# Shared-expert branch of the fused ViT tower: the first token-tile pairs move into the drain trips of the attention and routing pipeline

A Trainium2 kernel in raw Bass, reviewed for correctness before it was run.

## The reference

~~~python
import numpy as np
import jax
import jax.numpy as jnp
def _softmax(x, axis=-1):
    return jax.nn.softmax(x, axis=axis)
def _gelu(x):
    return jax.nn.gelu(x, approximate=True)
def _silu(x):
    return jax.nn.silu(x)
def _sigmoid(x):
    return jax.nn.sigmoid(x)
def _layernorm(x, axis=-1, eps=1e-05):
    m = jnp.mean(x, axis=axis, keepdims=True)
    v = jnp.var(x, axis=axis, keepdims=True)
    return (x - m) / jnp.sqrt(v + eps)
def _scatter_add(tgt, idx, src, axis=0):
    return tgt.at[idx].add(src)
def _segment_sum(src, seg, n):
    return jax.ops.segment_sum(src, seg, n)
kernel_name = 'mk_vit_tower_d1_tok_img512_r4_a38f97'
def setup_inputs(seed: int=0):
    np.random.seed(seed)
    _w = jnp.asarray
    def _rec_inputs():
        import jax
        import jax.numpy as jnp
        _rk = jax.random.key(seed)
        x = 7.57192e-06 + 1.00007 * jax.random.normal(jax.random.fold_in(_rk, 1), (128, 64, 64, 3), jnp.float32)
        return x
    x = _rec_inputs()
    def _L0_tok_setup():
        import jax, jax.numpy as jnp
        import numpy as np
        B, H, W, C = (64, 224, 224, 3)
        P, D = (16, 128)
        LN_EPS = 0.001
        def _shift4(x):
            pad = lambda a, spec: jnp.pad(a, spec)
            right = pad(x[:, :, :-1, :], ((0, 0), (0, 0), (1, 0), (0, 0)))
            left = pad(x[:, :, 1:, :], ((0, 0), (0, 0), (0, 1), (0, 0)))
            down = pad(x[:, :-1, :, :], ((0, 0), (1, 0), (0, 0), (0, 0)))
            up = pad(x[:, 1:, :, :], ((0, 0), (0, 1), (0, 0), (0, 0)))
            return [right, left, down, up]
        key = jax.random.key(seed)
        k0, k1, k2 = jax.random.split(key, 3)
        x = jax.random.normal(k0, (B, H, W, C), jnp.float32)
        conv_w = jax.random.normal(k1, (P, P, 5 * C, D), jnp.float32) * 0.02
        conv_b = jnp.zeros((D,), jnp.float32)
        gamma = jnp.ones((D,), jnp.float32)
        beta = jnp.zeros((D,), jnp.float32)
        dense_w = jax.random.normal(k2, (D, D), jnp.float32) * 0.02
        dense_b = jnp.zeros((D,), jnp.float32)
        return {'x': x, 'conv_w': conv_w, 'conv_b': conv_b, 'gamma': gamma, 'beta': beta, 'dense_w': dense_w, 'dense_b': dense_b}
    _L0_tok_all = _L0_tok_setup()
    _L0_tok_in = {k: v for k, v in _L0_tok_all.items() if k in ('conv_w', 'conv_b', 'gamma', 'beta', 'dense_w', 'dense_b')}
    del _L0_tok_all
    def _L0_attn_setup():
        import jax, jax.numpy as jnp
        import numpy as np
        import math
        HEADS = 8
        key = jax.random.key(seed)
        ks = jax.random.split(key, 9)
        B, T, E = (2, 512, 128)
        s = 1.0 / math.sqrt(E)
        return {'x': jax.random.normal(ks[0], (B, T, E), jnp.float32), 'wq': jax.random.normal(ks[1], (E, E), jnp.float32) * s, 'bq': jax.random.normal(ks[2], (E,), jnp.float32) * s, 'wk': jax.random.normal(ks[3], (E, E), jnp.float32) * s, 'bk': jax.random.normal(ks[4], (E,), jnp.float32) * s, 'wv': jax.random.normal(ks[5], (E, E), jnp.float32) * s, 'bv': jax.random.normal(ks[6], (E,), jnp.float32) * s, 'wg': jax.random.normal(ks[7], (E, E), jnp.float32) * s, 'bg': jax.random.normal(ks[8], (E,), jnp.float32) * s}
    _L0_attn_all = _L0_attn_setup()
    _L0_attn_in = {k: v for k, v in _L0_attn_all.items() if k in ('wq', 'bq', 'wk', 'bk', 'wv', 'bv', 'wg', 'bg')}
    del _L0_attn_all
    def _L0_ffn_setup():
        import jax, jax.numpy as jnp
        import numpy as np
        E = 64
        K = 2
        D = 128
        H = 64
        NSH = 2
        ROUTE_SCALE = 2.5
        CAP = 256
        STD = 0.02
        key = jax.random.key(seed)
        ks = jax.random.split(key, 8)
        x = jax.random.normal(ks[0], (4, 512, D), dtype=jnp.float32)
        gate_w = jax.random.normal(ks[1], (E, D), dtype=jnp.float32) * STD
        w1 = jax.random.normal(ks[2], (E, D, H), dtype=jnp.float32) * STD
        w3 = jax.random.normal(ks[3], (E, D, H), dtype=jnp.float32) * STD
        w2 = jax.random.normal(ks[4], (E, H, D), dtype=jnp.float32) * STD
        sw1 = jax.random.normal(ks[5], (D, H * NSH), dtype=jnp.float32) * STD
        sw3 = jax.random.normal(ks[6], (D, H * NSH), dtype=jnp.float32) * STD
        sw2 = jax.random.normal(ks[7], (H * NSH, D), dtype=jnp.float32) * STD
        return {'x': x, 'gate_w': gate_w, 'w1': w1, 'w3': w3, 'w2': w2, 'sw1': sw1, 'sw3': sw3, 'sw2': sw2}
    _L0_ffn_all = _L0_ffn_setup()
    _L0_ffn_in = {k: v for k, v in _L0_ffn_all.items() if k in ('gate_w', 'w1', 'w3', 'w2', 'sw1', 'sw3', 'sw2')}
    del _L0_ffn_all
    return {'x': x, 'L0_tok_conv_w': _L0_tok_in['conv_w'], 'L0_tok_conv_b': _L0_tok_in['conv_b'], 'L0_tok_gamma': _L0_tok_in['gamma'], 'L0_tok_beta': _L0_tok_in['beta'], 'L0_tok_dense_w': _L0_tok_in['dense_w'], 'L0_tok_dense_b': _L0_tok_in['dense_b'], 'L0_attn_wq': _L0_attn_in['wq'], 'L0_attn_bq': _L0_attn_in['bq'], 'L0_attn_wk': _L0_attn_in['wk'], 'L0_attn_bk': _L0_attn_in['bk'], 'L0_attn_wv': _L0_attn_in['wv'], 'L0_attn_bv': _L0_attn_in['bv'], 'L0_attn_wg': _L0_attn_in['wg'], 'L0_attn_bg': _L0_attn_in['bg'], 'L0_ffn_gate_w': _L0_ffn_in['gate_w'], 'L0_ffn_w1': _L0_ffn_in['w1'], 'L0_ffn_w3': _L0_ffn_in['w3'], 'L0_ffn_w2': _L0_ffn_in['w2'], 'L0_ffn_sw1': _L0_ffn_in['sw1'], 'L0_ffn_sw3': _L0_ffn_in['sw3'], 'L0_ffn_sw2': _L0_ffn_in['sw2']}
def reference(x, L0_tok_conv_w, L0_tok_conv_b, L0_tok_gamma, L0_tok_beta, L0_tok_dense_w, L0_tok_dense_b, L0_attn_wq, L0_attn_bq, L0_attn_wk, L0_attn_bk, L0_attn_wv, L0_attn_bv, L0_attn_wg, L0_attn_bg, L0_ffn_gate_w, L0_ffn_w1, L0_ffn_w3, L0_ffn_w2, L0_ffn_sw1, L0_ffn_sw3, L0_ffn_sw2):
    import jax
    import jax.numpy as jnp
    def _L0_tok_ref(x, conv_w, conv_b, gamma, beta, dense_w, dense_b):
        import jax, jax.numpy as jnp
        import numpy as np
        B, H, W, C = (64, 224, 224, 3)
        P, D = (16, 128)
        LN_EPS = 0.001
        def _shift4(x):
            pad = lambda a, spec: jnp.pad(a, spec)
            right = pad(x[:, :, :-1, :], ((0, 0), (0, 0), (1, 0), (0, 0)))
            left = pad(x[:, :, 1:, :], ((0, 0), (0, 0), (0, 1), (0, 0)))
            down = pad(x[:, :-1, :, :], ((0, 0), (1, 0), (0, 0), (0, 0)))
            up = pad(x[:, 1:, :, :], ((0, 0), (0, 1), (0, 0), (0, 0)))
            return [right, left, down, up]
        xs = jnp.concatenate([x, *_shift4(x)], axis=-1)
        y = jax.lax.conv_general_dilated(xs, conv_w, window_strides=(P, P), padding='VALID', dimension_numbers=('NHWC', 'HWIO', 'NHWC')) + conv_b
        y = y.reshape(y.shape[0], -1, D)
        mu = jnp.mean(y, axis=-1, keepdims=True)
        var = jnp.mean(jnp.square(y - mu), axis=-1, keepdims=True)
        y = (y - mu) * jax.lax.rsqrt(var + LN_EPS) * gamma + beta
        return y @ dense_w + dense_b
    def _L0_attn_ref(x, wq, bq, wk, bk, wv, bv, wg, bg):
        import jax, jax.numpy as jnp
        import numpy as np
        import math
        HEADS = 8
        B, T, E = x.shape
        H = HEADS
        D = E // H
        gammas = 1.0 - 2.0 ** (-5.0 - jnp.arange(H, dtype=jnp.float32))
        q = (x @ wq.T + bq).reshape(B, T, H, D)
        k = (x @ wk.T + bk).reshape(B, T, H, D)
        v = (x @ wv.T + bv).reshape(B, T, H, D)
        idx = jnp.arange(T)
        rel = idx[None, :] - idx[:, None]
        decay = jnp.where(rel[None] >= 0, gammas[:, None, None] ** rel[None].astype(jnp.float32), 0.0)
        scores = jnp.einsum('bihd,bjhd->bhij', q, k) / math.sqrt(D)
        scores = scores * decay[None]
        out = jnp.einsum('bhij,bjhd->bihd', scores, v).reshape(B, T, E)
        gate = jax.nn.silu(x @ wg.T + bg)
        return gate * out
    def _L0_ffn_ref(x, gate_w, w1, w3, w2, sw1, sw3, sw2):
        import jax, jax.numpy as jnp
        import numpy as np
        E = 64
        K = 2
        D = 128
        H = 64
        NSH = 2
        ROUTE_SCALE = 2.5
        CAP = 256
        STD = 0.02
        bs, slen, d = x.shape
        xf = x.reshape(-1, d)
        logits = xf @ gate_w.T
        scores = jax.nn.sigmoid(logits.astype(jnp.float32))
        top_scores, top_idx = jax.lax.top_k(scores, K)
        top_scores = top_scores / (top_scores.sum(-1, keepdims=True) + 1e-20)
        top_scores = top_scores * ROUTE_SCALE
        flat_e = top_idx.reshape(-1)
        x_pairs = jnp.repeat(xf, K, axis=0)
        oh = jax.nn.one_hot(flat_e, E, dtype=jnp.int32)
        pos = jnp.take_along_axis(jnp.cumsum(oh, axis=0), flat_e[:, None], axis=1)[:, 0] - 1
        buf = jnp.zeros((E, CAP, d), dtype=xf.dtype).at[flat_e, pos].set(x_pairs, mode='drop')
        h = jax.nn.silu(jnp.einsum('ecd,edh->ech', buf, w1)) * jnp.einsum('ecd,edh->ech', buf, w3)
        y = jnp.einsum('ech,ehd->ecd', h, w2)
        valid = (pos < CAP)[:, None]
        y_pairs = jnp.where(valid, y[flat_e, jnp.minimum(pos, CAP - 1)], 0.0)
        routed = (y_pairs.reshape(-1, K, d) * top_scores[..., None].astype(xf.dtype)).sum(axis=1)
        shared = jax.nn.silu(xf @ sw1) * (xf @ sw3) @ sw2
        return (shared + routed).reshape(bs, slen, d)
    h = _L0_tok_ref(x, L0_tok_conv_w, L0_tok_conv_b, L0_tok_gamma, L0_tok_beta, L0_tok_dense_w, L0_tok_dense_b)
    h = h + _L0_attn_ref(_layernorm(h, axis=-1), L0_attn_wq, L0_attn_bq, L0_attn_wk, L0_attn_bk, L0_attn_wv, L0_attn_bv, L0_attn_wg, L0_attn_bg)
    h = h + _L0_ffn_ref(_layernorm(h, axis=-1), L0_ffn_gate_w, L0_ffn_w1, L0_ffn_w3, L0_ffn_w2, L0_ffn_sw1, L0_ffn_sw3, L0_ffn_sw2)
    return h
_drawn_inputs = setup_inputs
def setup_inputs(seed=0):
    import zlib
    import numpy as np
    out = dict(_drawn_inputs(seed))
    spreads = {'L0_tok_conv_b': (0.0, 0.1),
     'L0_tok_gamma': (1.0, 0.2),
     'L0_tok_beta': (0.0, 0.1),
     'L0_tok_dense_b': (0.0, 0.1)}
    factors = {'L0_ffn_gate_w': 8.0,
     'L0_ffn_w1': 8.0,
     'L0_ffn_w3': 8.0,
     'L0_ffn_w2': 8.0,
     'L0_ffn_sw1': 8.0,
     'L0_ffn_sw3': 8.0,
     'L0_ffn_sw2': 8.0}
    for name, (base, spread) in spreads.items():
        noise = np.random.default_rng([zlib.crc32(name.encode()), seed]).standard_normal(out[name].shape)
        drawn = base * np.exp(spread * noise) if base else spread * noise
        out[name] = jnp.asarray(drawn.astype(out[name].dtype))
    for name, factor in factors.items():
        out[name] = (out[name] * factor).astype(out[name].dtype)
    return out
~~~

## The kernel before

This version passed the check below.

Parts that the change does not touch are left out, as marked.

~~~python
from contextlib import ExitStack
import numpy as np
import concourse.bass as bass
from concourse import mybir
F32 = mybir.dt.float32
BF16 = mybir.dt.bfloat16
I32 = mybir.dt.int32
U32 = mybir.dt.uint32
ALU = mybir.AluOpType
ACT = mybir.ActivationFunctionType
AX = mybir.AxisListType
P = 128
IMAGES, SIDE, CH = 128, 64, 3
PATCH = 16
GRID = SIDE // PATCH
T = GRID * GRID
TOKENS = IMAGES * T
NT = TOKENS // P
TG = 4
NG = NT // TG
GN = TG * P
TS = 2
NS = NT // TS
GB = IMAGES // NG
KP = PATCH * PATCH * CH
NCH = KP // P
NL = 3
HC = NCH // NL
EDGE = PATCH * CH
HEADS = 8
HD = P // HEADS
QM = 4
BP = 32
TB = 64
NTB = P // TB
AVC = QM * TB
NE = 64
TOPK = 2
CAP = 256
HID = 64
BLK = 128
EG = 4
NEG = NE // EG
NOV = 32
NWL = 4
WEX = NE // NWL
LN_TOK, LN = 1e-3, 1e-5
ROUTE_SCALE = 2.5
SLOTS = NE * CAP + NOV * BLK
DROP = SLOTS
ROWS = SLOTS + P
# ... lines 52 to 70 left out
NC_DECAY = HEADS * TB
NC_CONST = 3 * P + 2 * NE + QM + NC_DECAY
def tower(nc, xp, xe, wp, we, sq, w13, w2, vecs, rows, cst, out):
    ctx = ExitStack()
    with ctx:
        def sb(name, shape, dt=F32):
            return ctx.enter_context(nc.sbuf_tensor(name, shape, dt))
        def sem(name):
            return ctx.enter_context(nc.semaphore(name))
        buf = nc.dram_tensor("expert_rows", (ROWS, P), F32, kind="Internal").ap()
        C = sb("C", [P, NC_CONST])
# ... lines 82 to 88 left out
        V = sb("V", [P, 5])
        conv_b, gamma, beta, bq, bk = (V[:, n:n + 1] for n in range(5))
        R = sb("R", [P, 3 * P])
        vg_bias, dense_bias = R[:, 0:2 * P], R[:, 2 * P:3 * P]
        SQ = sb("SQ", [P, 8 * P + NE])
# ... lines 94 to 96 left out
        EW = sb("EW", [P, 2, NE, P])
        late_half = EW[:, 1].rearrange("p e n -> p (e n)")
        WP = late_half[:, 0:NCH * 5 * P].rearrange("p (l s c d) -> p l s c d", l=NL, s=5, c=HC)
        W = sb("W", [P, NCH, P])
        WE = sb("WE", [2 * EDGE, 2, P])
        gdw = sb("gdw", [P, P])
        WD = sb("WD", [P, P])
# ... lines 104 to 112 left out
        FILLR = 16
        fill = late_half[:, NCH * 5 * P:NCH * 5 * P + FILLR * P].rearrange("p (r d) -> p r d", r=FILLR)
        XR = 8
        X = sb("X", [P, 2, NCH, GN])
        XE = sb("XE", [2 * EDGE, 2, 2, GN])
# ... lines 118 to 121 left out
        EPS, VE = sb("EPS", [P, 3]), sb("VE", [P, 3])
        stats = sb("stats", [P, 3, 6])
        MV = sb("MV", [P, 2, 3, 2])
        RS = sb("RS", [P, 2, 3])
        NM = sb("NM", [P, 2, 3])
# ... lines 127 to 130 left out
        ST = sb("ST", [P, 2, HEADS, TB])
# ... lines 132 to 137 left out
        OH = sb("OH", [P, 4, TOPK, NE], BF16)
# ... lines 139 to 146 left out
        NW = 6
        NY = 4
# ... lines 149 to 170 left out
        bank = [ctx.enter_context(nc.psum_tensor(f"bank{n}", [P, 512], F32)) for n in range(5)]
        S = ctx.enter_context(nc.psum_tensor("scores", [P, 2, 512], F32))
        bank += [S[:, 0], S[:, 1], ctx.enter_context(nc.psum_tensor("bank7", [P, 512], F32))]
        CONV, A, TR, QK, VG, S0, S1, O = bank
        XT = A, S1
        GU = bank[2:4]
        Y = bank[4:6]
        SH1, SH3 = CONV[:, 0:TS * P], CONV[:, TS * P:2 * TS * P]
        c_in, decay_in, v_in, r_in, sq_in, we_in = (sem(n) for n in (
            "c_in", "decay_in", "v_in", "r_in", "sq_in", "we_in"))
        wp_in = [sem(f"wp_in{n}") for n in range(NL)]
        x_in = [[sem(f"x_in{n}_{part}") for part in range(NL + 1)] for n in range(2)]
        filled_tile, filled = sem("filled_tile"), sem("filled")
        spare_filled, drop_filled = sem("spare_filled"), sem("drop_filled")
        ones_set = sem("ones_set")
        w_ready, wd_in_ready, wd_ps, wd_ready, cvec_ready, bqm_ready, before_ready = (sem(n) for n in (
            "w_ready", "wd_in_ready", "wd_ps", "wd_ready", "cvec_ready", "bqm_ready", "before_ready"))
        conv_ps, yT_ready = sem("conv_ps"), sem("yT_ready")
        y_ps, ystat, h_ready, hstat, rs_ready, nm_ready, bvg_ready = (sem(n) for n in (
            "y_ps", "ystat", "h_ready", "hstat", "rs_ready", "nm_ready", "bvg_ready"))
        xn_ready, turned, xT_ready = sem("xn_ready"), sem("turned"), sem("xT_ready")
        qk_ps, vg_ps, qk_ready, vg_ready, g_ready = (sem(n) for n in (
            "qk_ps", "vg_ps", "qk_ready", "vg_ready", "g_ready"))
        s_ps, st_ready, av_ps, av_read, h2stat, h2_ready = (sem(n) for n in (
            "s_ps", "st_ready", "av_ps", "av_read", "h2stat", "h2_ready"))
        xf_ready, lg_ps, th_ready, oh_ready = (sem(n) for n in (
            "xf_ready", "lg_ps", "th_ready", "oh_ready"))
        acc_ready, pos_ps, pos_read, slot_ready = (sem(n) for n in (
            "acc_ready", "pos_ps", "pos_read", "slot_ready"))
        sent = [sem(f"sent{n}") for n in range(XR)]
        dve_step, pool_step = sem("dve_step"), sem("pool_step")
        count_ps, list_ready = sem("count_ps"), sem("list_ready")
        xb_in = [sem(f"xb_in{n}") for n in range(NW + 1)]
        w13_in, w2_in = [sem(f"w13_in{n}") for n in range(NWL)], [sem(f"w2_in{n}") for n in range(NWL)]
        ow_in = sem("ow_in")
        xbT_ps, xbT_ready, gu_ps, gs_ready, hT_ready, ey_ps, ys_ready = (sem(n) for n in (
            "xbT_ps", "xbT_ready", "gu_ps", "gs_ready", "hT_ready", "ey_ps", "ys_ready"))
        put, put_over, put_late = [sem(f"put{n}") for n in range(NY)], sem("put_over"), sem("put_late")
        sh_ps, shg_ready, shT_ready, so_ps, so_ready = (sem(n) for n in (
            "sh_ps", "shg_ready", "shT_ready", "so_ps", "so_ready"))
        pr_in = [sem(f"pr_in{n}") for n in range(NS)]
        fin_ready, stored = sem("fin_ready"), sem("stored")
        block = ctx.enter_context(nc.Block())
        NB = NEG + 1
        OVER = NEG - NY
        def group(i):
            return i if i < OVER else i - 1
        def loaded(i):
            return (NW, EG) if i == OVER else (group(i) % NW, group(i) // NW + 1)
        def run_before(g):
            return g + 1 if g < OVER else g + 2
        def stores(i):
            return len(range(i % NY, min(i, OVER), NY))
        MORE = NOV // EG - 1
        LAST = NT + 5
        FIRST2, LAST2 = 1, NT + 3
        def turns(i):
            return min(max(i - FIRST2 + 1, 0), LAST2 - FIRST2 + 1)
        FILLS = NE * CAP // P // FILLR
        SPARES = NOV * BLK // P // FILLR
        PACE = 6
        assert FILLS * FILLR * P == NE * CAP and SPARES * FILLR * P == NOV * BLK
        def first_blocks(g):
            return buf[g * EG * CAP:(g + 1) * EG * CAP].rearrange("(e s) w -> s e w", e=EG)[0:BLK]
        @block.sync
        def _(sp):
            def load_group(g):
                if g >= 2:
                    sp.wait_ge(conv_ps, g - 1)
                for n in range(NL):
                    if g == 0:
                        sp.dma_start(WP[:, n], wp[n]).then_inc(wp_in[n], 16)
                    sp.dma_start(X[:, g % 2, n * HC:(n + 1) * HC], xp[g, :, n * HC:(n + 1) * HC]
                                 ).then_inc(x_in[g % 2][n], 16)
                sp.dma_start(XE[:, g % 2], xe[g]).then_inc(x_in[g % 2][NL], 16)
            load_group(0)
            sp.dma_start(WE[:, :, :], we.rearrange("(c k) d -> k c d", k=2 * EDGE)).then_inc(we_in, 16)
            sp.dma_start(V[:, :], vecs).then_inc(v_in, 16)
            sp.dma_start(SQ[:, :], sq).then_inc(sq_in, 16)
            sp.dma_start(C[:, 0:NC_CONST - NC_DECAY], cst[:, 0:NC_CONST - NC_DECAY]).then_inc(c_in, 16)
            sp.dma_start(R[:, :], rows.partition_broadcast(P)).then_inc(r_in, 16)
            load_group(1)
            sp.dma_start(decay, cst[:, NC_CONST - NC_DECAY:]).then_inc(decay_in, 16)
            sp.wait_ge(filled_tile, 1)
            sp.dma_start(buf[SLOTS:ROWS], fill[:, 0]).then_inc(drop_filled, 16)
            main = buf[0:NE * CAP].rearrange("(p r) w -> p r w", p=P)
            spare = buf[NE * CAP:SLOTS].rearrange("(p r) w -> p r w", p=P)
            for n in range(FILLS):
                if n == 3:
                    load_group(2)
                sp.dma_start(main[:, n * FILLR:(n + 1) * FILLR], fill[:, :, :]).then_inc(filled, 16)
            load_group(3)
            for n in range(SPARES):
                sp.wait_ge(y_ps, PACE + n)
                sp.dma_start(spare[:, n * FILLR:(n + 1) * FILLR], fill[:, :, :]).then_inc(spare_filled, 16)
            def load_weights():
                for n in range(NWL):
                    c = slice(n * WEX, (n + 1) * WEX)
                    sp.wait_ge(y_ps, PACE + SPARES + n)
                    sp.dma_start(EW[:, 0, c], w13[c].rearrange("e d n -> d e n")).then_inc(w13_in[n], 16)
                sp.wait_ge(w_ready, NL)
                sp.wait_ge(filled, 16 * FILLS)
# ... lines 273 to 318 left out
            ov = out.rearrange("(t p) d -> p t d", p=P)
            for p in range(NS):
                sp.wait_ge(fin_ready, p + 1)
                sp.dma_start(ov[:, p * TS:(p + 1) * TS], h[:, p * TS:(p + 1) * TS]).then_inc(stored, 16)
            sp.wait_ge(stored, 16 * NS)
        @block.tensor
        def _(pe):
# ... lines 326 to 396 left out
            def places(t):
                pe.wait_ge(oh_ready, t + 1)
                if t == 0:
                    pe.wait_ge(before_ready, 1)
                    pe.wait_ge(ones_set, 1)
                pe.wait_ge(acc_ready, t + 1)
                if t >= 1:
                    pe.wait_ge(pos_read, t)
                for k in range(TOPK):
                    nc.tensor.matmul(O[:, 0:NE], before[:, :], OH[:, t % 4, k], start=(k == 0), stop=False)
                nc.tensor.matmul(O[:, 0:NE], ones[:, :], acc[:, t % 3], start=False, stop=True).then_inc(pos_ps, 1)
            def logits(t):
                pe.wait_ge(xT_ready, turns(t + 4))
                nc.tensor.matmul(TR[:, 0:NE], x2T[:, t], gw, start=True, stop=True).then_inc(lg_ps, 1)
            def shared_up(p):
                pe.wait_ge(xT_ready, turns(TS * (p + 1) + 3))
                if p == 0:
                    pe.wait_ge(yT_ready, NG)
                else:
                    pe.wait_ge(so_ready, p)
                x = x2T[:, p * TS:(p + 1) * TS].rearrange("p t n -> p (t n)")
                nc.tensor.matmul(SH1, s1, x, start=True, stop=True)
                nc.tensor.matmul(SH3, s3, x, start=True, stop=True).then_inc(sh_ps, 1)
            def shared_down(p):
                pe.wait_ge(shT_ready, p + 1)
                for n in range(TS):
                    mm = nc.tensor.matmul(SH1[:, n * P:(n + 1) * P], shT[:, n], s2, start=True, stop=True)
                mm.then_inc(so_ps, 1)
            for j in range(NCH + 2):
                conv(0, j)
            pe.wait_ge(c_in, 16)
            pe.wait_ge(sq_in, 16)
            pe.wait_ge(wd_in_ready, 1)
            nc.tensor.matmul(QK[:, 0:P], center, gdw[:, :], start=True, stop=True)
            nc.tensor.matmul(VG[:, 0:P], betab[:, :], dw, start=True, stop=True).then_inc(wd_ps, 1)
            pe.wait_ge(wd_ready, 1)
            pe.wait_ge(cvec_ready, 1)
            def conv_step(i, n):
                g, j = (i + 1) // TG + 1, 2 * ((i + 1) % TG) + n
                if i == 0:
                    conv(g, n)
                if g < NG:
                    conv(g, j)
            embed(0)
            for i in range(LAST):
                conv_step(i, 0)
                if 0 <= i - 3 < NT:
                    attend(i - 3)
                if i + 1 < NT:
                    embed(i + 1)
                if 0 <= i - 5 < NT:
                    places(i - 5)
                if 0 <= i - 2 < NT:
                    scores(i - 2)
                if FIRST2 <= i <= LAST2:
                    turn(i)
                conv_step(i, 1)
                if 0 <= i - 4 < NT:
                    logits(i - 4)
                if 0 <= i - 1 < NT:
                    project(i - 1)
            pe.wait_ge(acc_ready, NT + 1)
            pe.wait_ge(pos_read, NT)
            nc.tensor.matmul(O[:, 0:NE], ones[:, :], acc[:, NT % 3], start=True, stop=True).then_inc(count_ps, 1)
            def turn_rows(q, u, v=0, first=False, back=2):
                if not first:
                    pe.wait_ge(xbT_ready, q - back + 1)
                for e in range(EG):
                    mm = nc.tensor.transpose(XT[u][:, e * BLK:(e + 1) * BLK], xb[:, v, e], ident)
                mm.then_inc(xbT_ps, 1)
            def gate_up(q, u, w, first=False, back=2):
                if not first:
                    pe.wait_ge(hT_ready, q - back + 1)
                pe.wait_ge(xbT_ready, q + 1)
                for e in range(EG):
                    mm = nc.tensor.matmul(GU[u][:, e * BLK:(e + 1) * BLK], w[:, e], xbT[:, u, e],
                                          start=True, stop=True)
                mm.then_inc(gu_ps, 1)
            def down(q, u, w, first=False, back=2):
                if not first:
                    pe.wait_ge(ys_ready, q - back + 1)
                pe.wait_ge(hT_ready, q + 1)
                for e in range(EG):
                    mm = nc.tensor.matmul(Y[u][:, e * P:(e + 1) * P], hT[HID:P, u, e], w[HID:P, e],
                                          start=True, stop=True)
                mm.then_inc(ey_ps, 1)
            for i in range(NB + 2):
                if i < NB:
                    v, uses = loaded(i)
                    pe.wait_ge(xb_in[v], 16 * uses)
                    turn_rows(i, i % 2, v, first=i < 2)
                if 0 <= i - 1 < NB:
                    q = i - 1
                    if q == OVER:
                        pe.wait_ge(ow_in, 32 * EG)
                        gate_up(q, q % 2, w13o)
                    else:
                        g = group(q)
                        pe.wait_ge(w13_in[g * EG // WEX], 16)
                        gate_up(q, q % 2, EW[:, 0, g * EG:(g + 1) * EG], first=q < 2)
                if 0 <= i - 2 < NB:
                    q = i - 2
                    if q == OVER:
                        down(q, q % 2, w2o)
                    else:
                        g = group(q)
                        pe.wait_ge(w2_in[g * EG // WEX], 16)
                        down(q, q % 2, EW[:, 1, g * EG:(g + 1) * EG], first=q < 2)
            for p in range(NS):
                shared_up(p)
                shared_down(p)
            more = pe.value_load(ovn[0:1, 0:1], min_val=0, max_val=NOV // EG - 1)
            for n in range(MORE):
                with pe.If(more > n):
                    pe.wait_ge(xb_in[NW], 16 * EG * (n + 2))
                    pe.wait_ge(ow_in, 32 * EG * (n + 2))
                    turn_rows(n + NB, 0, NW, back=1)
                    gate_up(n + NB, 0, w13o, back=1)
                    down(n + NB, 0, w2o, back=1)
        @block.scalar
        def _(act):
            def evac_y(g):
                act.wait_ge(conv_ps, g + 1)
                if g == 0:
                    act.wait_ge(v_in, 16)
                if g >= 2:
                    act.wait_ge(y_ps, TG * (g - 1))
                nc.scalar.activation(yT[:, g % 2].rearrange("d (b p) -> d b p", p=T),
                                     CONV[:, :].rearrange("d (p b) -> d b p", p=T),
                                     ACT.Identity, bias=conv_b).then_inc(yT_ready, 1)
            def evac_turned(i):
                act.wait_ge(turned, turns(i))
                a, f = 0 <= i - 1 < NT, 0 <= i - 4 < NT
                if a and i - 3 >= 0:
                    act.wait_ge(vg_ps, i - 2)
                if a and f:
                    first, second = i - 4, NT + (i - 1) % 2
                    out, src = xT[:, first:second + 1:second - first], TR[:, 0:2 * P].rearrange("p (k n) -> p k n", k=2)
                elif a:
                    out, src = xnT[:, (i - 1) % 2], TR[:, P:2 * P]
                else:
                    out, src = x2T[:, i - 4], TR[:, 0:P]
                nc.scalar.activation(out, src, ACT.Copy).then_inc(xT_ready, 1)
            def norm_h(t):
                act.wait_ge(nm_ready, t + 2)
                if t >= 2:
                    act.wait_ge(turned, turns(t - 1))
                b = (t + 1) % 2
                nc.scalar.activation(xn[:, t % 2], h[:, t], ACT.Identity, bias=NM[:, b, 1:2], scale=RS[:, b, 1:2]
                                     ).then_inc(xn_ready, 1)
            def norm_h2(t):
                act.wait_ge(nm_ready, t + 5)
                if t >= XR:
                    act.wait_ge(sent[t % XR], 16 * TOPK * (t // XR))
                    act.wait_ge(turned, turns(t - XR + 4))
                b = t % 2
                nc.scalar.activation(xrow[:, t % XR], h[:, t], ACT.Identity, bias=NM[:, b, 2:3], scale=RS[:, b, 2:3]
                                     ).then_inc(xf_ready, 1)
            def evac_qk(t):
                act.wait_ge(qk_ps, t + 1)
                if t == 0:
                    act.wait_ge(bqm_ready, 1)
                if t >= 2:
                    act.wait_ge(s_ps, t - 1)
                for m in range(QM):
                    nc.scalar.activation(qm[:, t % 2, m], QK[:, 0:P], ACT.Identity,
                                         bias=bqm[:, m:m + 1], scale=head[:, m:m + 1])
                nc.scalar.activation(kT[:, t % 2], QK[:, P:2 * P], ACT.Identity, bias=bk).then_inc(qk_ready, 1)
            def evac_vg(t):
                act.wait_ge(vg_ps, t + 1)
                if t >= 4:
                    act.wait_ge(av_ps, t - 3)
                    act.wait_ge(av_read, t - 3)
                nc.scalar.activation(vg[:, t % 4, 0:P], VG[:, 0:P], ACT.Copy).then_inc(vg_ready, 1)
                nc.scalar.activation(vg[:, t % 4, P:2 * P], VG[:, P:2 * P], ACT.Silu).then_inc(g_ready, 1)
            def tanhs(t):
                act.wait_ge(lg_ps, t + 1)
                if t >= 2:
                    act.wait_ge(oh_ready, t - 1)
                nc.scalar.activation(th[:, t % 2], TR[:, 0:NE], ACT.Tanh, scale=0.5).then_inc(th_ready, 1)
            def shared_gate(p):
                act.wait_ge(sh_ps, p + 1)
                if p >= 1:
                    act.wait_ge(shT_ready, p)
                nc.scalar.activation(shg[:, :], SH1, ACT.Silu).then_inc(shg_ready, 1)
            evac_y(0)
            act.wait_ge(wd_ps, 1)
            nc.scalar.activation(WD[:, :], QK[:, 0:P], ACT.Copy).then_inc(wd_ready, 1)
            for i in range(LAST):
                if 0 <= i - 4 < NT:
                    norm_h2(i - 4)
                if 0 <= i - 1 < NT:
                    norm_h(i - 1)
                if FIRST2 <= i <= LAST2:
                    evac_turned(i)
                if 0 <= i - 4 < NT:
                    tanhs(i - 4)
                if i % TG == 2 and i // TG + 1 < NG:
                    evac_y(i // TG + 1)
                if 0 <= i - 1 < NT:
                    evac_qk(i - 1)
                    evac_vg(i - 1)
            def evac_rows(q, u, v=0, first=False, back=2):
                act.wait_ge(xbT_ps, q + 1)
                if not first:
                    act.wait_ge(gu_ps, q - back + 1)
                nc.scalar.activation(xbT[:, u].rearrange("p e s -> p (e s)"), XT[u][:, :], ACT.Copy
                                     ).then_inc(xbT_ready, 1)
            def gate(q, u, v=0, first=False, back=2):
                act.wait_ge(gu_ps, q + 1)
                if not first:
                    act.wait_ge(hT_ready, q - back + 1)
                nc.scalar.activation(gs[HID:P, u], GU[u][0:HID, :], ACT.Silu).then_inc(gs_ready, 1)
            for i in range(NB + 1):
                if i < NB:
                    evac_rows(i, i % 2, first=i < 2)
                if 0 <= i - 1 < NB:
                    gate(i - 1, (i - 1) % 2, first=i - 1 < 2)
            for p in range(NS):
                shared_gate(p)
            more = act.value_load(ovn[0:1, 0:1], min_val=0, max_val=NOV // EG - 1)
            for n in range(MORE):
                with act.If(more > n):
                    evac_rows(n + NB, 0, back=1)
                    gate(n + NB, 0, back=1)
        @block.vector
        def _(dve):
            steps = [0]
            def own(ins):
                steps[0] += 1
                ins.then_inc(dve_step, 1)
                dve.wait_ge(dve_step, steps[0])
            for n in range(NL):
                dve.wait_ge(wp_in[n], 16)
                c = slice(n * HC, (n + 1) * HC)
                own(nc.vector.tensor_tensor(W[:, c], WP[:, n, 0], WP[:, n, 1], ALU.add))
                for s in range(2, 5):
                    ins = nc.vector.tensor_tensor(W[:, c], W[:, c], WP[:, n, s], ALU.add)
                    if s == 4:
                        ins.then_inc(w_ready, 1)
                    else:
                        own(ins)
            dve.wait_ge(v_in, 16)
            dve.wait_ge(sq_in, 16)
            nc.vector.tensor_scalar(gdw[:, :], dw, gamma, None, ALU.mult)
            nc.vector.tensor_copy(betab[:, :], beta.to_broadcast([P, P])).then_inc(wd_in_ready, 1)
            dve.wait_ge(c_in, 16)
            nc.vector.tensor_copy(before[:, :], before_f).then_inc(before_ready, 1)
            nc.vector.tensor_scalar(bqm[:, :], head, bq, None, ALU.mult).then_inc(bqm_ready, 1)
            dve.wait_ge(r_in, 16)
            dve.wait_ge(wd_ps, 1)
            nc.vector.tensor_tensor(cvec[:, :], VG[:, 0:P], dense_bias, ALU.add).then_inc(cvec_ready, 1)
            def step(ins):
                steps[0] += 1
                ins.then_inc(dve_step, 1)
                return steps[0]
            def y_stats(t):
                dve.wait_ge(y_ps, t + 1)
                if t == 0:
                    dve.wait_ge(ones_set, 1)
                s = step(nc.vector.bn_stats(stats[:, 0], A[:, 0:P]))
                dve.wait_ge(dve_step, s)
                nc.vector.bn_aggr(MV[:, t % 2, 0], stats[:, 0]).then_inc(ystat, 1)
            def choose(t):
                dve.wait_ge(th_ready, t + 1)
# ... lines 662 to 693 left out
                dve.wait_ge(pos_read, t + 1)
                s = step(nc.vector.tensor_reduce(pos[:, :], mpos[:, :, :], AX.X, ALU.add))
                dve.wait_ge(dve_step, s)
                s = step(nc.vector.tensor_tensor(over[:, t], pos[:, :], limit[:, :], ALU.is_gt))
                dve.wait_ge(dve_step, s)
                nc.vector.scalar_tensor_tensor(out=slots[:, :, t], in0=over[:, t], scalar=float(DROP), in1=pos[:, :],
                                               op0=ALU.mult, op1=ALU.max).then_inc(slot_ready, 1)
            def embedded(t):
                dve.wait_ge(rs_ready, t + 1)
                if t == 0:
                    dve.wait_ge(cvec_ready, 1)
                nc.vector.scalar_tensor_tensor(out=h[:, t], in0=A[:, P:2 * P], scalar=RS[:, t % 2, 0:1],
                                               in1=cvec[:, :], op0=ALU.mult, op1=ALU.add).then_inc(h_ready, 1)
                dve.wait_ge(h_ready, t + 1)
                s = step(nc.vector.bn_stats(stats[:, 1], h[:, t]))
                dve.wait_ge(dve_step, s)
                nc.vector.bn_aggr(MV[:, (t + 1) % 2, 1], stats[:, 1]).then_inc(hstat, 1)
            def decay_scores(t):
                dve.wait_ge(s_ps, t + 1)
                if t == 0:
                    dve.wait_ge(decay_in, 16)
                if t >= 2:
                    dve.wait_ge(av_ps, t - 1)
                nc.vector.tensor_tensor(
                    ST[:, t % 2].rearrange("p (n m) i -> p n (m i)", m=QM), S[:, :, 0:QM * TB],
                    decay.rearrange("p (n f) -> p n f", n=2), ALU.mult).then_inc(st_ready, 1)
            def shared_hidden(p):
                dve.wait_ge(shg_ready, p + 1)
                if p >= 1:
                    dve.wait_ge(so_ps, p)
                nc.vector.tensor_tensor(shT[:, :].rearrange("p t n -> p (t n)"), SH3, shg[:, :],
                                        ALU.mult).then_inc(shT_ready, 1)
            def shared_add(p):
                dve.wait_ge(so_ps, p + 1)
                hp = h[:, p * TS:(p + 1) * TS].rearrange("p t n -> p (t n)")
                nc.vector.tensor_tensor(hp, SH1, hp, ALU.add).then_inc(so_ready, 1)
            y_stats(0)
            for i in range(LAST):
                if 0 <= i - 3 < NT:
                    decay_scores(i - 3)
                if 0 <= i - 5 < NT:
                    choose(i - 5)
                if i < NT:
                    embedded(i)
                if 0 <= i - 3 < NT:
                    gated(i - 3)
                if i + 1 < NT:
                    y_stats(i + 1)
                if 0 <= i - 3 < NT:
                    attended(i - 3)
                if 0 <= i - 5 < NT:
                    place(i - 5)
            dve.wait_ge(count_ps, 1)
            own(nc.vector.scalar_tensor_tensor(out=ovw[:, :], in0=expert, scalar=-float(CAP), in1=O[:, 0:NE],
                                               op0=ALU.mult, op1=ALU.add))
            own(nc.vector.scalar_tensor_tensor(out=ovv[:, :], in0=ovw[:, :], scalar=BLK + 0.5, in1=left,
                                               op0=ALU.is_gt, op1=ALU.mult))
            for n in range(NOV // 8):
                src, dst = (ovv, ovw) if n % 2 == 0 else (ovw, ovv)
                own(nc.vector.max(ovl[:, 8 * n:8 * n + 8], src[:, :]))
                if n < NOV // 8 - 1:
                    own(nc.vector.match_replace(dst[:, :], ovl[:, 8 * n:8 * n + 8], src[:, :], 0.0))
            own(nc.vector.tensor_scalar(ovf[:, :], ovl[:, :], -1.0, float(NE), ALU.mult, ALU.add))
            nc.vector.tensor_scalar(ovm[:, :], ovl[:, :], 0.5, None, ALU.is_gt)
            own(nc.vector.tensor_scalar(ova[:, :], expert[:, 0:NOV], -1.0, -float(BLK), ALU.add, ALU.mult))
            own(nc.vector.tensor_tensor(ovm[:, :], ovm[:, :], ova[:, :], ALU.mult))
            own(nc.vector.scalar_tensor_tensor(out=ovm[:, :], in0=expert[:, 0:NOV], scalar=float(BLK),
                                               in1=ovm[:, :], op0=ALU.mult, op1=ALU.add))
            nc.vector.scalar_tensor_tensor(out=ovrow[:, :], in0=ovf[:, :], scalar=float(CAP),
                                           in1=ovm[:, :], op0=ALU.mult, op1=ALU.add)
            nc.vector.tensor_scalar(ovexp[:, :], ovf[:, :], float(NE - 1), None, ALU.min)
            own(nc.vector.tensor_scalar(ovc[:, :], ovl[:, ::EG], 0.5, None, ALU.is_gt))
            own(nc.vector.tensor_reduce(ovs[:, :], ovc[:, 1:], AX.X, ALU.add))
            nc.vector.tensor_copy(ovn[:, :], ovs[:, :]).then_inc(list_ready, 1)
            chosen = top[:, :, 0:TOPK]
            own(nc.vector.tensor_scalar(chosen, chosen, 0.5, 0.5, ALU.mult, ALU.add))
            own(nc.vector.scalar_tensor_tensor(out=ssum[:, :, :], in0=top[:, :, 0:1], scalar=1e-20,
                                               in1=top[:, :, 1:2], op0=ALU.add, op1=ALU.add))
            own(nc.vector.reciprocal(srec[:, :, :], ssum[:, :, :]))
            own(nc.vector.scalar_tensor_tensor(out=pw[:, :, :], in0=chosen, scalar=ROUTE_SCALE,
                                               in1=srec[:, :, :].broadcast_to([P, NT, TOPK]),
                                               op0=ALU.mult, op1=ALU.mult))
            own(nc.vector.scalar_tensor_tensor(out=pw[:, :, :], in0=over[:, :, :], scalar=0.5, in1=pw[:, :, :],
                                               op0=ALU.is_lt, op1=ALU.mult))
            def hidden(q, u, v=0, first=False, back=2):
                dve.wait_ge(gs_ready, q + 1)
                if not first:
                    dve.wait_ge(ey_ps, q - back + 1)
                nc.vector.tensor_tensor(hT[HID:P, u].rearrange("p e s -> p (e s)"), GU[u][HID:P, :],
                                        gs[HID:P, u], ALU.mult).then_inc(hT_ready, 1)
            def evac_out(q, u):
                dve.wait_ge(ey_ps, q + 1)
                z = q % NY if q < NB else 0
                if q >= NY:
                    dve.wait_ge(put[z], 16 * (stores(q) if q < NB else stores(NY * NB)))
                if q >= NB:
                    dve.wait_ge(put_late, 16 * (NB - 1 - OVER))
                if q >= NB or q == OVER + NY:
                    dve.wait_ge(put_over, 16 * EG * max(q - NB + 1, 1))
                nc.vector.tensor_copy(ys[:, z].rearrange("p e n -> p (e n)"), Y[u][:, :]).then_inc(ys_ready, 1)
            for i in range(NB + 2):
                if 0 <= i - 1 < NB:
                    hidden(i - 1, (i - 1) % 2, first=i - 1 < 2)
                if 0 <= i - 2 < NB:
                    evac_out(i - 2, (i - 2) % 2)
            for p in range(NS):
                shared_hidden(p)
                shared_add(p)
            more = dve.value_load(ovn[0:1, 0:1], min_val=0, max_val=NOV // EG - 1)
            for n in range(MORE):
                with dve.If(more > n):
                    hidden(n + NB, 0, back=1)
                    evac_out(n + NB, 0)
            for p in range(NS):
                dve.wait_ge(pr_in[p], 16 * TOPK * TS)
                dve.wait_ge(so_ready, p + 1)
                for k in range(TOPK):
                    for t in range(p * TS, (p + 1) * TS):
                        ins = nc.vector.scalar_tensor_tensor(out=h[:, t], in0=pr[:, t, k], scalar=pw[:, t, k:k + 1],
                                                             in1=h[:, t], op0=ALU.mult, op1=ALU.add)
                        if k < TOPK - 1:
                            last = step(ins)
                    if k < TOPK - 1:
                        dve.wait_ge(dve_step, last)
                ins.then_inc(fin_ready, 1)
        @block.gpsimd
        def _(pool):
            steps = [0]
            def own(ins):
                steps[0] += 1
                ins.then_inc(pool_step, 1)
                pool.wait_ge(pool_step, steps[0])
            pool.memset(fill[:, :, :], 0.0).then_inc(filled_tile, 1)
            pool.memset(mhalf[:, :], -0.5)
            pool.memset(MV[:, :, :, :], 1.0)
            pool.memset(EPS[:, 0:1], LN_TOK)
            pool.memset(EPS[:, 1:3], LN)
            own(pool.memset(ones[:, :], 1.0))
            pool.sem_inc(ones_set, 1)
            pool.wait_ge(c_in, 16)
            pool.tensor_scalar(acc[:, 0], expert, CAP / P, None, ALU.mult).then_inc(acc_ready, 1)
            pool.memset(bvg[:, :], 0.0)
            pool.wait_ge(r_in, 16)
            own(pool.tensor_copy(bpart[:, 0], vg_bias))
            own(pool.tensor_tensor(brest[:, 0], vg_bias, bpart[:, 0], ALU.subtract))
            own(pool.tensor_copy(bpart[:, 1], brest[:, 0]))
            own(pool.tensor_tensor(brest[:, 1], brest[:, 0], bpart[:, 1], ALU.subtract))
            own(pool.tensor_copy(bpart[:, 2], brest[:, 1]))
            for n in range(3):
                own(pool.tensor_copy(bvg[n * BP:n * BP + 1], bpart[n * BP:n * BP + 1, n]))
            pool.sem_inc(bvg_ready, 1)
            def rstd(i):
# ... lines 846 to 871 left out
            def send(t, k):
# ... lines 873 to 877 left out
                pool.indirect_dma_start(
                    buf, bass.IndirectOffsetOnAxis(ap=slots[:, k, t:t + 1], axis=0),
                    xrow[:, t % XR], None).then_inc(sent[t % XR], 16)
            for i in range(LAST):
                if i <= LAST2:
                    rstd(i)
# ... lines 884 to 907 left out
def kernel(x, L0_tok_conv_w, L0_tok_conv_b, L0_tok_gamma, L0_tok_beta, L0_tok_dense_w, L0_tok_dense_b,
# ... lines 909 to 940 left out
    for name, a in (("xp", xp), ("xe", xe), ("wp", wp), ("we", we), ("sq", sq), ("w13", w13),
# ... lines 942 to 944 left out
        args.append(nc.dram_tensor(name, a.shape, mybir.dt.from_np(a.dtype), kind="ExternalInput").ap())
    res = nc.dram_tensor("out", (TOKENS, P), F32, kind="ExternalOutput").ap()
# ... lines 947 to 950 left out
~~~

## The change

In the last five trips of the main loop, `i = NT .. LAST-1`, the pipeline is draining and the engines are partly idle. The change uses those trips to run the shared expert for the first `EARLY = LAST - NT` pairs of token tiles, one pair per trip. PE, ACT and DVE each get their stage of the pair at a fixed place in the trip, and the down projection and residual add follow one trip later. The remaining pairs stay after the routed-expert loop, with the same helpers and the same running semaphore counts.

~~~diff
--- before.py
+++ after.py
@@ -222,8 +222,9 @@
         def stores(i):
             return len(range(i % NY, min(i, OVER), NY))
         MORE = NOV // EG - 1
         LAST = NT + 5
+        EARLY = LAST - NT
         FIRST2, LAST2 = 1, NT + 3
         def turns(i):
             return min(max(i - FIRST2 + 1, 0), LAST2 - FIRST2 + 1)
         FILLS = NE * CAP // P // FILLR
@@ -439,10 +440,14 @@
                     conv(g, j)
             embed(0)
             for i in range(LAST):
                 conv_step(i, 0)
+                if i > NT:
+                    shared_down(i - 1 - NT)
                 if 0 <= i - 3 < NT:
                     attend(i - 3)
+                if i >= NT:
+                    shared_up(i - NT)
                 if i + 1 < NT:
                     embed(i + 1)
                 if 0 <= i - 5 < NT:
                     places(i - 5)
@@ -454,8 +459,9 @@
                 if 0 <= i - 4 < NT:
                     logits(i - 4)
                 if 0 <= i - 1 < NT:
                     project(i - 1)
+            shared_down(EARLY - 1)
             pe.wait_ge(acc_ready, NT + 1)
             pe.wait_ge(pos_read, NT)
             nc.tensor.matmul(O[:, 0:NE], ones[:, :], acc[:, NT % 3], start=True, stop=True).then_inc(count_ps, 1)
             def turn_rows(q, u, v=0, first=False, back=2):
@@ -501,9 +507,9 @@
                     else:
                         g = group(q)
                         pe.wait_ge(w2_in[g * EG // WEX], 16)
                         down(q, q % 2, EW[:, 1, g * EG:(g + 1) * EG], first=q < 2)
-            for p in range(NS):
+            for p in range(EARLY, NS):
                 shared_up(p)
                 shared_down(p)
             more = pe.value_load(ovn[0:1, 0:1], min_val=0, max_val=NOV // EG - 1)
             for n in range(MORE):
@@ -595,8 +601,10 @@
                     evac_y(i // TG + 1)
                 if 0 <= i - 1 < NT:
                     evac_qk(i - 1)
                     evac_vg(i - 1)
+                if i >= NT:
+                    shared_gate(i - NT)
             def evac_rows(q, u, v=0, first=False, back=2):
                 act.wait_ge(xbT_ps, q + 1)
                 if not first:
                     act.wait_ge(gu_ps, q - back + 1)
@@ -611,9 +619,9 @@
                 if i < NB:
                     evac_rows(i, i % 2, first=i < 2)
                 if 0 <= i - 1 < NB:
                     gate(i - 1, (i - 1) % 2, first=i - 1 < 2)
-            for p in range(NS):
+            for p in range(EARLY, NS):
                 shared_gate(p)
             more = act.value_load(ovn[0:1, 0:1], min_val=0, max_val=NOV // EG - 1)
             for n in range(MORE):
                 with act.If(more > n):
@@ -736,14 +744,19 @@
                 if i < NT:
                     embedded(i)
                 if 0 <= i - 3 < NT:
                     gated(i - 3)
+                if i > NT:
+                    shared_add(i - 1 - NT)
                 if i + 1 < NT:
                     y_stats(i + 1)
                 if 0 <= i - 3 < NT:
                     attended(i - 3)
                 if 0 <= i - 5 < NT:
                     place(i - 5)
+                if i >= NT:
+                    shared_hidden(i - NT)
+            shared_add(EARLY - 1)
             dve.wait_ge(count_ps, 1)
             own(nc.vector.scalar_tensor_tensor(out=ovw[:, :], in0=expert, scalar=-float(CAP), in1=O[:, 0:NE],
                                                op0=ALU.mult, op1=ALU.add))
             own(nc.vector.scalar_tensor_tensor(out=ovv[:, :], in0=ovw[:, :], scalar=BLK + 0.5, in1=left,
@@ -795,9 +808,9 @@
                 if 0 <= i - 1 < NB:
                     hidden(i - 1, (i - 1) % 2, first=i - 1 < 2)
                 if 0 <= i - 2 < NB:
                     evac_out(i - 2, (i - 2) % 2)
-            for p in range(NS):
+            for p in range(EARLY, NS):
                 shared_hidden(p)
                 shared_add(p)
             more = dve.value_load(ovn[0:1, 0:1], min_val=0, max_val=NOV // EG - 1)
             for n in range(MORE):
~~~

## The check

The check is the build for the chip, then a run in the instruction-level simulator with its race detector on. The run must end, and the outputs must be finite and agree with the reference within bounds. The ways it can end:

A. it passes
B. a data race: two accesses to the same memory (SBUF, PSUM or DRAM) that nothing orders, a PSUM bank conflict among them
C. a semaphore race: a wait that different increments can meet, or an increment or clear that is not ordered with a wait and can change what the wait sees
D. deadlock or hang: instructions wait on each other for ever, whether the build finds the cycle, the simulator stops, or the run times out
E. NaN or inf turns up in an output or on the way
F. wrong values: finite, but they differ from the reference by more than the check allows
G. a read of memory that was never written or still holds another tile's data, or an access out of bounds
H. the build refuses the kernel: no space, an operand or instruction that the hardware rules do not allow, or a check of the builder such as low-precision accumulation
I. the chip stops the program with an error

## The review, before the run

Constants: `NT = 16`, `LAST = 21`, `EARLY = 5`, `NS = 8`, and `turns(i) = min(max(i, 0), 19)`. Up, gate and hidden for pair p run at `i = 16 + p`. Down and add run at `i = 17 + p`, and those of pair 4 follow the loop. The late loops run p = 5, 6, 7 on all three engines, so each helper runs eight times in order.

**CONV bank (SH1, SH3).**
- The last `conv` call is at i = 10 (g = 3, j = 7). At i = 11, g is already 4. `evac_y(3)` is also at i = 10.
- `shared_up(0)` waits `yT_ready, NG`, and four `evac_y` calls supply that count.
- Within a pair, `sh_ps` orders the ACT read of SH1, and `shg_ready` orders the DVE read of SH3. `shT_ready` precedes the PE rewrite of SH1, and `so_ps` precedes the DVE add.
- `pe.wait_ge(so_ready, p)` holds the next pair until that add has read SH1.
- Both up matmuls have `start=True` and `stop=True`, so the bank-wide clear of written bits, which the Trainium skill's PSUM page describes, breaks no open sum.
- XT, GU and Y use the other banks.

**x2T.** Tile t is evacuated at trip t + 4. Pair p needs tile 2p + 1, hence 2p + 5 evacuations, which is exactly `turns(TS * (p + 1) + 3)`. Later strided evacuations start at tile 2p + 2 or above, so even their bounding range misses the pair being read.

**h.** `shared_add(p)` rewrites tiles 2p and 2p + 1, at most 9 in the early part.
- Their readers on ACT, `norm_h` and `norm_h2`, finish by trip 13.
- The order is carried by `xf_ready`, `turned`, `xT_ready`, `sh_ps`, `shg_ready`, `shT_ready` and `so_ps`. The same chain covers the DVE write in `attended`.
- `attended(14)` and `attended(15)` touch other tiles.
- The final combine still waits `so_ready, p + 1`, so the order of addition per tile is unchanged.

**shg and shT.** ACT rewrites shg only after `shT_ready, p`. DVE rewrites shT only after `so_ps, p`. Counts continue across the split: p = 5 needs `so_ready` 5, `shT_ready` 5 and `so_ps` 5, which the early part supplies.

**Deadlock, trip 17.**
- PE `shared_down(0)` waits for DVE's `shared_hidden(0)` at the end of trip 16. That needs ACT's `shared_gate(0)` at the end of its trip 16.
- ACT's trip 16 needs `turn(16)`, `logits(12)` and `project(15)`, all earlier in the PE queue.
- PE then issues `attend(14)` before `shared_up(1)`. DVE runs `gated(14)` before `shared_add(0)`, so the wait on `so_ready` 1 does not circle back through attention.
- `places(12)` comes after `shared_up(1)` on PE, and `place(12)` comes after `shared_add(0)` on DVE, the same direction.

**Deadlock, trips 18 to 20.** The pattern repeats.
- At trip 20, `shared_down(3)` leads to `shared_add(3)`, then `shared_up(4)`, then `places(15)`, then `place(15)`, then `shared_hidden(4)`.
- After the loop PE issues `shared_down(4)` before the count matmul, and DVE issues `shared_add(4)` before `dve.wait_ge(count_ps, 1)`.
- Of DVE's work, Pool's statistics for trip i need only `attended(i - 4)`, done by DVE in trip i - 1.

**Weights and names.** PE has waited `sq_in` before the loop, so s1, s2 and s3 are loaded. Every moved helper is defined above its first use. No moved helper touches `dve_step`, so its running numbers stay right.

**Shapes and numerics.** Operands are unchanged: 256 columns per up matmul in half a bank. Nothing new can produce NaN or inf.

**Least trust.** The declarations of `shg` and `shT` are among the omitted lines. The code does alias storage elsewhere (`late_half` holds WP and fill). A view over X, XE or yT would still be ordered by the `yT_ready` wait and PE order. A view over attention storage such as ST, vg or qm would now race with trips 16 to 18. The visible indexing looks like plain tensors, but no shown line settles it. Omitted waits in the sync and pool tails are a smaller doubt, since total counts are unchanged.

Chances: A 0.86, B 0.06, C 0.01, D 0.03, E 0.005, F 0.02, G 0.005, H 0.005, I 0.005.

Forecast: A

## The result

The version passed the check. It also gave the right result on a Trainium2 chip.

## An earlier try

An earlier version of this change deadlocked:

~~~text
DeadlockException: Deadlock detected!
simulate(): machine quiescent with 19 timeline(s) still parked — deadlock:
  core 0 I-118: parked on SemWait { wait: SyncWait { sync_type: semaphore, id: 164, ant_name: Some("sent4"), wait_mode: sem_ge_imm, wait_value: Some(64), wait_reg: None }, receive_overhead_ns: 0 }
  core 0 I-2548: parked on DeviceAcquire { device: Engine { engine: PE, component: WAIT_STAGE }, role: OTHER, parts: DeviceParts { mask: 65535, mode: 0 } }
  core 0 I-2548: parked on SemWait { wait: SyncWait { sync_type: semaphore, id: 205, ant_name: Some("so_ready"), wait_mode: sem_ge_imm, wait_value: Some(1), wait_reg: None }, receive_overhead_ns: 29 }
  core 0 I-2549: parked on DeviceAcquire { device: Engine { engine: PE, component: WAIT_STAGE }, role: OTHER, parts: DeviceParts { mask: 65535, mode: 0 } }
  core 0 I-2552: parked on DeviceAcquire { device: Engine { engine: PE, component: WAIT_STAGE }, role: OTHER, parts: DeviceParts { mask: 65535, mode: 0 } }
  core 0 I-3537: parked on SemWait { wait: SyncWait { sync_type: semaphore, id: 139, ant_name: Some("turned"), wait_mode: sem_ge_imm, wait_value: Some(17), wait_reg: None }, receive_overhead_ns: 8 }
[cut]
~~~

From that version to this one:

~~~diff
--- before.py
+++ after.py
@@ -739,26 +739,26 @@
             for i in range(LAST):
                 if 0 <= i - 3 < NT:
                     decay_scores(i - 3)
                 if 0 <= i - 5 < NT:
                     choose(i - 5)
                 if i < NT:
                     embedded(i)
                 if 0 <= i - 3 < NT:
                     gated(i - 3)
+                if i > NT:
+                    shared_add(i - 1 - NT)
                 if i + 1 < NT:
                     y_stats(i + 1)
                 if 0 <= i - 3 < NT:
                     attended(i - 3)
                 if 0 <= i - 5 < NT:
                     place(i - 5)
-                if i > NT:
-                    shared_add(i - 1 - NT)
                 if i >= NT:
                     shared_hidden(i - NT)
             shared_add(EARLY - 1)
             dve.wait_ge(count_ps, 1)
             own(nc.vector.scalar_tensor_tensor(out=ovw[:, :], in0=expert, scalar=-float(CAP), in1=O[:, 0:NE],
                                                op0=ALU.mult, op1=ALU.add))
             own(nc.vector.scalar_tensor_tensor(out=ovv[:, :], in0=ovw[:, :], scalar=BLK + 0.5, in1=left,
                                                op0=ALU.is_gt, op1=ALU.mult))
             for n in range(NOV // 8):
~~~

## Which parts matter

Each of these was run through the same check:

- the change without its part at lines 443 to 458 (from `if 0 <= i - 3 < NT:`) of the kernel before: deadlocked ("DeadlockException: Deadlock detected! / simulate(): machine quiescent with 42 timeline(s) still parked — deadlock: /   core 0 I-118: parked on SemWait { wait: SyncWait { sync_type: semaphore, id: 163, ant_name: Some("sent3"), wait_mode: sem_ge_imm, wait_value: Some(64), wait_reg: None }, receive_overhead_ns: 0 }")
- the change without its part at lines 505 to 505 (from `for p in range(NS):`) of the kernel before: failed with a data race ("PsumBankConflict: PSUM bank conflict (core 0): Activation READ(bank0) and the earlier PE WRITE(bank0) both use PSUM bank 0, partitions 0-31, and nothing orders them: the earlier instruction is PE instruction #783 and engine Activation is only synchronized with PE instructions through #773. Two engines may not access one 2048-byte PSUM bank within the same 32-partition quadrant at the same time, reads included and whether or not their bytes overlap (here partitions 0-127 on PE and 0-127 on Activation): the bank is one single-ported RAM per partition and t")

## Why

**The order of queues in the drain trips carries the change.** With `NT = 16` and `LAST = 21`, pair p has `shared_up(i - NT)` in trip 16 + p. Its `shared_down(i - 1 - NT)` and `shared_add(i - 1 - NT)` fall in trip 17 + p.

In trip 17 PE issues `shared_down(0)`, `attend(14)`, `shared_up(1)`, `places(12)`, in that order. `shared_up(1)` stops at `pe.wait_ge(so_ready, p)` until `shared_add(0)` has run. DVE now issues `gated(14)`, `shared_add(0)`, `attended(14)`, `place(12)`. So `shared_add(0)` needs only PE work that stands ahead of `shared_up(1)`.

**The earlier try decides this point.** It had the same calls, with `shared_add` after `place`. On DVE `place(12)` then stood first and `shared_add(0)` behind it. On PE `shared_up(1)` stood first and `places(12)` behind it.

`place(12)` needs `dve.wait_ge(pos_read, t + 1)`, the 13th read of the position sums, and PE produces those sums in `places(12)`. Each engine's first item waited for the other's second.

The trace fits:
- I-2548, which the trace also lists against PE's wait stage, is parked on `so_ready` at 1. On PE only `shared_up(1)` asks for that value.
- `turned` at 17 is what `evac_turned(17)` asks for, and `turn(17)` stands behind `shared_up(1)` on PE.
- `sent4` at 64 needs both sends of tile 12 (4 + 8), which cannot go before `place(12)`.

Moving `shared_add` above `attended` and `place` was the whole repair.

**The three engines must move together.** The run without the part at lines 443 to 458 leaves out PE's early calls, while ACT and DVE keep theirs. ACT stops at the end of trip 16 in `shared_gate(0)`, at `act.wait_ge(sh_ps, p + 1)`.

PE gets no further than `logits(13)` in trip 17, which waits for 17 evacuations. The 17th is ACT's `evac_turned(17)`, which stands behind `shared_gate(0)`. PE's first remaining `shared_up` comes after that loop, so neither can move, and the run deadlocked.

**Counts across the split.** `for p in range(EARLY, NS):` starts at 5, where the early part has left `sh_ps`, `shT_ready`, `so_ps` and `so_ready`. With PE's loop left at `range(NS)`, PE repeats pairs 0 to 4. Their waits ask for at most 4 on `so_ready`, 5 on `shT_ready`, 4 on `yT_ready` and 13 on `xT_ready`, all already reached, so nothing holds PE back.

The repeated `shared_up(0)` raises `sh_ps` to 6, which is what ACT's `shared_gate(5)` awaits. PE then goes on writing `CONV`, which is `bank[0]`, and nothing orders those writes with ACT's read. That run reported the conflict between an Activation read and a PE write on bank 0.

**The CONV bank itself.** The last `conv` call is at trip 10, and `pe.wait_ge(yT_ready, NG)` waits for all four evacuations before the first shared write. Inside a pair, `sh_ps`, `shg_ready`, `shT_ready`, `so_ps` and `so_ready` pass the bank from PE to ACT to DVE and back.

**Operands.** Pair p reads tiles up to 2p + 1 of `x2T`, which need 2p + 5 turns, exactly `turns(TS * (p + 1) + 3)`. The early pairs change `h` only up to tile 9, whose `norm_h2` is in trip 13. `so_ready` still guards the final sum.

**Not settled.** The start of `place`, the bodies of `gated`, `attended` and PE's `attend`, and parts of the Pool code are left out. So which Pool step held back tile 11 (`sent3` at 64) is not shown. Moving `shared_up` above `attend`, or `shared_add` only below `attended`, was not run. No timing is shown.

## On a chip

The Trainium skill's PSUM page says that two engines meeting in one bank and quadrant raise an error on the chip and can give wrong data, so the bank's semaphore chain must hold at the chip's own timing, which a simulator pass alone does not exercise. Here a Trainium2 run also gave the right result. Whether either run entered the `If(more > n)` blocks is not shown.

## The review in hindsight

The forecast was right. The deciding step was the trip 17 ordering: "`places(12)` comes after `shared_up(1)` on PE, and `place(12)` comes after `shared_add(0)` on DVE, the same direction." The earlier try had the same order on PE but the other order on DVE, and it deadlocked there. The statement on the split, "The late loops run p = 5, 6, 7 on all three engines", is the condition that the run with PE's loop left at `range(NS)` broke.

One step rests on no printed line: "Pool's statistics for trip i need only `attended(i - 4)`". The body of `rstd` is left out, so this should have been marked as an assumption. The least trust went to possible aliasing of `shg` and `shT`, and B got twice the chance of D. The run of the final version reported no race, and the one slip on record was an ordering of queues.

## What to carry to other kernels

When work is woven into an existing software pipeline, write out each engine's queue for one trip and follow every new wait to its producer. The producer must not stand behind something that needs an instruction queued after the waiter; in the earlier try, one call placed a few lines too late on DVE was enough to deadlock. When a loop is split into an early and a late part, move every engine's copy and start all the late loops at the same index. An engine that repeats trips can find its absolute semaphore waits already met, and here its writes met another engine's read of the same PSUM bank with nothing to order them.
